# A change to a kernel

A Trainium2 kernel in raw Bass. Each change is traced through the code before it is run; then its result is given, and at the end why.

## The inputs

From the reference program:

~~~python
kernel_name = 'mk_adaln_d1_jaxref_r8_20db4c'
~~~

The reference program's inputs, by name, type and shape:

~~~text
L0_attn_x: float32 [4, 1024, 128]
L0_attn_in_ln_w: float32 [128]
L0_attn_in_ln_b: float32 [128]
L0_attn_q_ln_w: float32 [128]
L0_attn_q_ln_b: float32 [128]
L0_attn_k_ln_w: float32 [128]
L0_attn_k_ln_b: float32 [128]
L0_attn_out_ln_w: float32 [128]
L0_attn_out_ln_b: float32 [128]
L0_attn_W_in: float32 [128, 512]
L0_attn_W_out: float32 [256, 128]
L0_attn_Wq: float32 [128, 256]
L0_attn_bq: float32 [256]
L0_attn_Wk: float32 [128, 256]
L0_attn_bk: float32 [256]
L0_attn_smear_factor: float32 [16]
L0_attn_log_scale: float32 [16]
L0_ffn_Wg: float32 [8, 128]
L0_ffn_W1: float32 [8, 512, 128]
L0_ffn_b1: float32 [8, 512]
L0_ffn_W2: float32 [8, 128, 512]
L0_ffn_b2: float32 [8, 128]
L0_c: float32 [4, 128]
L0_wmod: float32 [128, 768]
~~~

## The kernel

This version passes the check below. Parts that the changes do not touch are left out, as marked.

~~~python
import math
from contextlib import ExitStack
import numpy as np
import concourse.bass as bass
from concourse import mybir
F32 = mybir.dt.float32
BF16 = mybir.dt.bfloat16
I32 = mybir.dt.int32
U32 = mybir.dt.uint32
ALU = mybir.AluOpType
ACT = mybir.ActivationFunctionType
AX = mybir.AxisListType
B, L, D = 4, 1024, 128
P = 128
NC = L // P
NT = B * NC
DE = 256
H = 16
DH = DE // H
HD = H // 2
E, HID = 8, 512
VW = DH + 1
HV = 8 * VW
EPS = 1e-5
BEHIND = 2
AHEAD = 2
REGION = B * L + P
XROWS = E * REGION + P
XW = D + 2
FT = (2 * B * L + E * (P - 1)) // P
RING = 8
AFF = 8
KNOWN = 6
FT1 = -(-(2 * B * P * KNOWN - E * (P - 1)) // P)
FT2 = FT - FT1
SEG = 2 * E
C_ID = 0
C_PM = C_ID + P
C_WQ = C_PM + 2
C_BM = C_WQ + P
C_LAM = C_BM + 2 * HV
C_WK = C_LAM + 2
C_TRI = C_WK + HD
C_ONE = C_TRI + P
C_IOTA = C_ONE + P
C_REG = C_IOTA + E
C_TAU = C_REG + E
C_ROW = C_TAU + FT
C_PAD = C_ROW + 2 * B
C_MASK = C_PAD + 1
C_N = C_MASK + H * P
SM_C = 0
SM_COL = SM_C + B
SM_HV = SM_COL + 6
SM_WG = SM_HV + 2 * H
SM_B1 = SM_WG + E
SM_N = SM_B1 + 4 * E
def slot(h):
    return 4 * (h % 8 // 2) + 2 * (h // 8) + h % 2
# ... lines 60 to 74 left out
        own = (t // DH)[:, None] == np.arange(8)[None, :].repeat(VW, 1)
# ... lines 76 to 88 left out
def until(eng, sem, value):
    if isinstance(value, int) and value <= 0:
        return
    eng.wait_ge(sem, value)
def build(nc, x, small, weights, rows, W_out, W1T, W2T, b2, wmod, consts, out):
    ctx = ExitStack()
    with ctx:
        def sb(name, shape, dt=F32):
            return ctx.enter_context(nc.sbuf_tensor(name, shape, dt))
        def psum(name, banks=1):
            return ctx.enter_context(nc.psum_tensor(name, [P, banks * 512], F32))
        def sem(name):
            return ctx.enter_context(nc.semaphore(name))
# ... lines 102 to 104 left out
        cst = sb("cst", [P, C_N])
        ident = cst[:, C_ID:C_ID + P]
# ... lines 107 to 119 left out
        deps = sb("deps", [P, H])
# ... lines 121 to 127 left out
        st = sb("st", [P, B, 6])
        mv = sb("mv", [P, AHEAD, B, 2])
        seen = sb("seen", [P, 3])
        seen_a = sb("seen_a", [P, 3])
        euler = sb("euler", [P, B])
        ve = sb("ve", [P, AHEAD, B])
        rstd = sb("rstd", [P, AHEAD, B])
        work = sb("work", [P, 4, B, D])
        ya, yb, sq, zt = (work[:, i, :, :] for i in range(4))
        qk = sb("qk", [P, 2 * DE])
        mx = sb("mx", [P, 2 * H])
        ex = sb("ex", [P, 2 * DE])
        sm = sb("sm", [P, 2, 2 * H])
        rs = sb("rs", [P, H])
        rk = sb("rk", [P, 2, H])
        k1 = sb("k1", [P, DE])
        k2 = sb("k2", [P, DE])
        kf = sb("kf", [P, 2, DE])
        kp = sb("kp", [P, B, DE])
        kw = sb("kw", [P, P])
        vs = sb("vs", [P, 2, H, VW])
        ps_ = sb("ps_", [P, B, DE])
        ep = sb("ep", [P, B, DE])
        qeo = sb("qeo", [P, 2, 2, 2, P])
        qT = sb("qT", [P, 2, 2 * P])
        qw = sb("qw", [P, 2, P])
        kT = sb("kT", [P, 2, P])
        Pm = sb("Pm", [P, H, P])
        state = sb("state", [P, B, H, 32])
        own_kv = sb("own_kv", [P, H, VW])
        oT = sb("oT", [P, 4, P])
        den = sb("den", [P, 2, H])
        epsq = sb("epsq", [P, 2, H])
        av = sb("av", [P, DE])
        gg = sb("gg", [P, DE])
        gT = sb("gT", [P, 2, P])
        nst = sb("nst", [P, 4, 6])
        nmv = sb("nmv", [P, 4, 2])
        nve = sb("nve", [P, 4])
        nmean = sb("nmean", [P, 4])
        nrs = sb("nrs", [P, 4])
        nshift = sb("nshift", [P, 4])
        nt = sb("nt", [P, 4, D])
        np_ = sb("np", [P, 3, D])
        aff = y_all[:, 4:4 + 3 * AFF, :].rearrange("p (u k) d -> p u k d", k=3)
# ... lines 173 to 216 left out
        def plan(width):
            nonlocal plan_at
            plan_at += width
            return wmod_sb[0:1, plan_at - width:plan_at]
# ... lines 221 to 224 left out
        cum2 = plan(4 * SEG).rearrange("p (i e) -> p i e", e=SEG)
        pad_i = cB[0:1, 3, 0:E + 1].bitcast(I32)
        xt = state[:, :, :, :].rearrange("p b h w -> p (b h w)")[:, 0:RING * XW].rearrange("p (u w) -> p u w", u=RING)
        ys = kp[:, :, :].rearrange("p b (u d) -> p (b u) d", d=D)
        X = nc.dram_tensor("expert_in", (XROWS, XW), F32).ap()
        Y = nc.dram_tensor("expert_out", (2 * NT * P, D), F32).ap()
        SS = psum("SS", 2)
        S0, S1 = SS[:, 0:512], SS[:, 512:]
        PA, PV, TD, TA, O, M = (psum(n) for n in ("PA", "PV", "TD", "TA", "O", "M"))
        S = (S0, S1)
        names = ("w w_k w_c w_mod w_modr w_mask w_out w_wo x_in0 x_in1 x_in2 sigE sigR ce cr cb mp mc mcb mg fold bp bc1 half_ok g1 "
                 "a_st a_mv a_ve a_rs a_y a_m a_st2 a_mv2 a_ve2 a_rs2 a_z a_zT a_za "
                 "pqk pvp mx vv vp d e ep1 sp sum r rk eq k2 ka kb k1 kf kw tq tk qT qt qw kt sc pm o u s1 st "
                 "oc g dn av gg tg gt y yc "
                 "b_out n_st n_mv n_ve n_rs n_yt n_xt n_x n_at n_zt n_pr n_af n_zT n_za "
                 "ww wb init c_r c_hT c_hs c_lg c_l c_m8 c_i8 c_if c_pk "
                 "c_us c_gap c_e2 c_w c_ps c_pl c_cnt c_di c_id c_sc0 c_sc1 c_sc2 "
                 "tile meta padd "
                 "f_xp f_xT f_ws f_m1 f_h f_m2 f_yb f_y o_v o_x "
                 + " ".join(f"f_xt{u} f_sc{u}" for u in range(RING)) + " " + " ".join(f"o_ld{c}" for c in range(NC)))
        s = {n: sem("s_" + n) for n in names.split()}
        block = ctx.enter_context(nc.Block())
        def bcast(ap, n):
            return ap.unsqueeze(2).to_broadcast([ap.shape[0], ap.shape[1], n])
        def expert_of(eng, t):
            at = meta_i[0:1, 1, t:t + 1] if isinstance(t, int) else meta_i[0:1, 1, bass.ds(t, 1)]
            return eng.value_load(at, min_val=0, max_val=E - 1)
        def tiles(n):
            every = ((0, n - 3, 0, "x"), (1, n - 2, 0, "y"), (2, n + 8, 4 * AHEAD, "a"), (3, n + 7, 4 * AHEAD, "z"))
            return [(i, m, m - lo, k) for i, m, lo, k in every if lo <= m < NT]
        def norms(n):
            return sum(len(tiles(i)) for i in range(n + 1))
        def affine_range(n):
            these = [i for i, _, _, _ in tiles(n) if i < 3]
            return (these[0], these[-1] + 1) if these else None
        def norm_input(i, m):
            if i == 3:
                return aff[:, (m - 3) % AFF, 2, :]
            return y_all[:, m % 4, :] if i == 1 else x_all[:, m, :]
        def h_tile(m):
            return aff[:, m % AFF, 0, :]
        def h_chunk(g):
            return aff[:, 4 * g % AFF:4 * g % AFF + 4, 0, :]
        def routed(c):
            return not isinstance(c, int) or c >= BEHIND
        def z_there(n):
            return not isinstance(n, int) or 4 * AHEAD <= n + 6 < NT
        def carried(n):
            return min(n, NT - B)
        heads = lambda ap: ap.rearrange("p (h f) -> p h f", f=DH)
        def outputs(c):
            if c < NC // 2:
                return y_all[:, 8 * c:8 * c + 8, :]
            at = 8 * (c - NC // 2) * D
            return w1T[:, at:at + 2 * B * D].rearrange("p (r d) -> p r d", d=D)
        def output(c, choice):
            return outputs(c).rearrange("p (b k) d -> p b k d", k=2)[:, :, choice, :]
        @block.sync
        def _(sp):
            def load_x(c):
                sp.dma_start(x_all[:, 4 * c:4 * c + 4, :],
                             x[:, c * P:(c + 1) * P, :].rearrange("b p d -> p b d")).then_inc(s[f"x_in{min(c, AHEAD)}"], 16)
            load_x(0)
            sp.dma_start(wraw[:, :], weights).then_inc(s["w"], 16)
            sp.dma_start(cst[:, 0:C_MASK], consts[:, 0:C_MASK]).then_inc(s["w_k"], 16)
            load_x(1)
            sp.dma_start(bqk[:, :], rows[:, 0:2 * DE]).then_inc(s["w_k"], 16)
            sp.dma_start(cst[:, C_MASK:], consts[:, C_MASK:]).then_inc(s["w_mask"], 16)
            sp.dma_start(wo_sb[:, :, :], W_out.rearrange("(h k) d -> k h d", h=2)).then_inc(s["w_wo"], 16)
            sp.dma_start(rowst[:, :], rows[:, 2 * DE:]).then_inc(s["w_out"], 16)
            for c in range(2, NC):
                load_x(c)
            def shift(c, b):
                n = c * 4 + b
                done = n + 1
                until(sp, s["k2"], done)
                sp.dma_start(kp[1:113, b, :], k2[0:112, :]).then_inc(s["ka"], 16)
                sp.dma_start(kp[113:128, b, :], k2[112:127, :]).then_inc(s["ka"], 16)
                if c < NC - 1:
                    until(sp, s["kf"], done)
                    sp.dma_start(kp[0:1, b, :], k2[127:128, :]).then_inc(s["kb"], 16)
            for b in range(B):
                shift(0, b)
# ... lines 308 to 313 left out
            def fetch(t):
                r = sp.value_load(meta_i[0:1, 0, t:t + 1], min_val=0, max_val=XROWS - P)
                u, turn = t % RING, t // RING
                until(sp, s[f"f_sc{u}"], 16 * turn)
                sp.dma_start(xt[:, u, :], X[bass.ds(r, P), :]).then_inc(s[f"f_xt{u}"], 16)
            sp.wait_ge(s["meta"], 1)
            sp.wait_ge(s["o"], NT)
            sp.wait_ge(s["st"], 2 * (NT - B))
            for i in range(2):
                sp.wait_ge(s[f"c_sc{i}"], 128 * KNOWN // 2)
# ... lines 324 to 337 left out
        def _(act):
# ... lines 339 to 345 left out
            act.activation(hexp[:, :], hv[:, 0, :], ACT.Exp, scale=-1.0).then_inc(s["sigE"], 1)
            act.activation(deps[:, :], hv[:, 1, :], ACT.Exp, scale=2.0).then_inc(s["sigE"], 1)
            act.wait_ge(s["mp"], 1)
            act.copy(mod[:, 0:2, 0:2 * D], S0[:, :].rearrange("p (b d) -> p b d", b=2)).then_inc(s["mc"], 1)
            act.wait_ge(s["w_k"], 32)
            def take_rest(b):
                act.wait_ge(s["mp"], b + 3)
                act.copy(mod[:, b, 2 * D:], (O, M, S0, S1)[b][:, :]).then_inc(s["mcb"], 1)
            def first_z(c):
                act.wait_ge(s["a_zT"], c + 1)
                act.activation(zT_all[:, c * 512:(c + 1) * 512], TA[:, :], ACT.Identity, bias=1.0).then_inc(s["a_za"], 1)
            def exponential(n):
                until(act, s["d"], n + 1)
                until(act, s["tq"], n)
                until(act, s["k1"], n)
                until(act, s["sum"], n)
                act.activation(ex[:, :], qk[:, :], ACT.Exp).then_inc(s["e"], 1)
            def values(n, b):
                until(act, s["pvp"], n + 1)
                until(act, s["u"], carried(n - 1))
                until(act, s["o"], n - 1)
                act.copy(vs[:, b % 2, :, 0:DH], heads(PV[:, 0:DE])).then_inc(s["vv"], 1)
                until(act, s["sp"], n - 3)
                act.copy(ps_[:, b, :], PV[:, DE:]).then_inc(s["vp"], 1)
                act.activation(ep[:, b, :], PV[:, DE:], ACT.Tanh, scale=0.5).then_inc(s["vp"], 1)
                until(act, s["vp"], 2 * n + 2)
                act.activation(ep[:, b, :], ep[:, b, :], ACT.Identity, bias=1.0).then_inc(s["ep1"], 1)
            def keys(n):
                until(act, s["tk"], n + 1)
                until(act, s["sc"], 4 * n)
                act.copy(kT[:, :, :], TD[:, 2 * P:].rearrange("p (i t) -> p i t", i=2)).then_inc(s["kt"], 1)
            def outputs_T(n):
                until(act, s["o"], n + 1)
                until(act, s["g"], n)
                act.copy(oT[:, :, :], O[:, :]).then_inc(s["oc"], 1)
            def queries(n, b):
                until(act, s["tq"], n + 1)
                until(act, s["qw"], n - 1)
                until(act, s["o"], n - 1)
                act.copy(qT[:, b % 2, :], TD[:, 0:2 * P]).then_inc(s["qT"], 1)
                until(act, s["qT"], n + 1)
                for par in range(2):
                    act.activation(qeo[:, b % 2, :, par, :], qT[:, b % 2, :].rearrange("p (i t) -> p i t", i=2), ACT.Copy,
                                   scale=cst[:, C_PM + par:C_PM + par + 1]).then_inc(s["qt"], 1)
            def normalise(n):
                until(act, s["n_rs"], 2 * n + 2)
                until(act, s["n_pr"], n)
                for i, m, count, k in tiles(n):
                    if k == "z":
                        until(act, s["n_zT"], count)
                    act.activation(nt[:, i, :], norm_input(i, m), ACT.Identity, bias=nshift[:, i:i + 1],
                                   scale=nrs[:, i:i + 1]).then_inc(s[f"n_{k}t"], 1)
            def take_h(g):
                until(act, s["c_hT"], g + 1)
                act.copy(hTs, PV[:, :]).then_inc(s["c_hs"], 1)
            def rows_of(g):
                until(act, s[f"c_sc{g % 2}"], 128 * (g // 2))
                until(act, s["n_af"], 4 * g + 7)
                act.copy(rows_at[g % 2][:, :, :, 0:D],
                         h_chunk(g).unsqueeze(2).to_broadcast([P, B, 2, D])).then_inc(s["c_r"], 1)
            def weigh(g):
                until(act, s["c_gap"], g + 1)
                act.activation(e2[:, :], gap[:, :], ACT.Exp).then_inc(s["c_e2"], 1)
# ... lines 409 to 455 left out
            def pad_region(e):
                r = act.value_load(pad_i[0:1, e:e + 1], min_val=0, max_val=XROWS - P)
                act.dma_start(X[bass.ds(r, P), :], pad[:, :]).then_inc(s["padd"], 16)
# ... lines 459 to 467 left out
            def expert(t):
                u = t % RING
                e = expert_of(act, t)
                until(act, s["f_m1"], t + 1)
                until(act, s["f_m2"], t - 1)
                for k in range(4):
                    act.activation(hT[:, u % 2, k, :], S[u % 2][:, k * P:(k + 1) * P], ACT.Gelu,
                                   bias=smallt[:, bass.ds(e * 4 + k + SM_B1, 1)]).then_inc(s["f_h"], 1)
# ... lines 476 to 498 left out
        def _(pool):
# ... lines 500 to 507 left out
            def keys(n):
                until(pool, s["rk"], n + 1)
                until(pool, s["kb"], min(n, NT - B) * 16)
                if n > NT - B:
                    until(pool, s["kf"], n)
                pool.tensor_tensor(heads(k2[:, :]), heads(ex[:, DE:]), bcast(rk[:, 1, :], DH),
                                   ALU.mult).then_inc(s["k2"], 1)
                until(pool, s["kf"], n)
                pool.tensor_tensor(heads(k1[:, :]), heads(ex[:, DE:]), bcast(rk[:, 0, :], DH),
                                   ALU.mult).then_inc(s["k1"], 1)
            def silu(n, b):
                until(pool, s["ep1"], n + 1)
                pool.tensor_tensor(ps_[:, b, :], ps_[:, b, :], ep[:, b, :], ALU.mult).then_inc(s["sp"], 1)
            def norm_power(n):
                lo, hi = tiles(n)[0][0], tiles(n)[-1][0] + 1
                until(pool, s["n_ve"], 2 * n + 2)
                pool.tensor_tensor(nrs[:, lo:hi], nve[:, lo:hi], half[:, lo:hi], ALU.pow).then_inc(s["n_rs"], 1)
                until(pool, s["n_rs"], 2 * n + 1)
                pool.tensor_tensor(nshift[:, lo:hi], nmean[:, lo:hi], nrs[:, lo:hi], ALU.mult).then_inc(s["n_rs"], 1)
            on = lambda k, lo=0: not isinstance(k, int) or lo <= k < NT
            def affine_products(n, b):
                if (span := affine_range(n)) is None:
                    return
                lo, hi = span
                for i, m, count, k in tiles(n):
                    if k != "z":
                        until(pool, s[f"n_{k}t"], count + 1)
                pool.tensor_tensor(np_[:, lo:hi, :], nt[:, lo:hi, :], grow[:, b, lo:hi, :], ALU.mult).then_inc(s["n_pr"], 1)
# ... lines 536 to 550 left out
            def send(g, i):
                at, choice, b = g % 2, i // B, i % B
                if i == 0:
                    until(pool, s["c_di"], g + 1)
                landed = s["c_sc2"] if g >= KNOWN else s[f"c_sc{at}"]
                pool.indirect_dma_start(
                    X, bass.IndirectOffsetOnAxis(ap=desti[:, at, choice, b:b + 1], axis=0),
                    rows_at[at][:, b, choice, :], None).then_inc(landed, 16)
            SENDS = {0: (0, 1, 2), 1: (3, 4, 5), 2: (6, 7)}
            def sends(c, b):
                if c > 0 and routed(c - 1):
                    for i in SENDS.get(b, ()):
                        send(c - 1 - BEHIND, i)
                if c == NC - 1 and b == 3:
                    for i in range(6):
                        send(KNOWN - 1, i)
            def gate(n, b):
                until(pool, s["av"], n + 1)
                until(pool, s["sp"], n + 1)
                until(pool, s["tg"], n)
                pool.tensor_tensor(gg[:, :], av[:, :], ps_[:, b, :], ALU.mult).then_inc(s["gg"], 1)
            def step(c, b):
# ... lines 573 to 576 left out
                if c < NC - 1:
                    until(pool, s["kf"], n + 1)
                    until(pool, s["u"], n)
                    pool.tensor_tensor(heads(kw[:, :]), heads(kf[:, b % 2, 0:P]), bcast(cst[:, C_WK:C_WK + HD], DH),
                                       ALU.mult).then_inc(s["kw"], 1)
                if n > 0:
                    gate(n - 1, (b - 1) % B)
# ... lines 584 to 603 left out
            def weigh(g):
                until(pool, s["c_gap"], g + 1)
                pool.tensor_tensor(e2[:, :], euler[:, :], gap[:, :], ALU.pow).then_inc(s["c_e2"], 1)
            def scatter(t):
                u = t % RING
                until(pool, s["f_y"], t + 1)
                pool.indirect_dma_start(
                    Y, bass.IndirectOffsetOnAxis(ap=xt[:, u, D + 1:D + 2].bitcast(I32), axis=0),
                    ys[:, u, :], None, bounds_check=2 * NT * P - 1, oob_is_err=False).then_inc(s[f"f_sc{u}"], 16)
            for i in range(6):
                send(NC - 2, i)
# ... lines 615 to 627 left out
        def _(dve):
            dve.memset(vs[:, :, :, :], 1.0).then_inc(s["g1"], 1)
            dve.memset(state[:, :, :, :], 0.0).then_inc(s["g1"], 1)
            def layernorm_sums(c, source, st_done, mv_done, ve_done):
                for b in range(B):
                    dve.bn_stats(st[:, b, :], source(b)).then_inc(s[st_done], 1)
                dve.wait_ge(s[st_done], c * 4 + 4)
                for b in range(B):
                    dve.bn_aggr(mv[:, c, b, :], st[:, b, :]).then_inc(s[mv_done], 1)
                dve.wait_ge(s[mv_done], c * 4 + 4)
                dve.tensor_scalar_add(ve[:, c, :], mv[:, c, :, 1], EPS).then_inc(s[ve_done], 1)
            def first_norm(c, dst):
                dve.wait_ge(s["a_rs"], c + 1)
                for b in range(B):
                    dve.tensor_scalar(dst[:, b, :], x_all[:, c * 4 + b, :], mv[:, c, b, 0:1], rstd[:, c, b:b + 1],
                                      ALU.subtract, ALU.mult).then_inc(s["a_y"], 1)
            def modulate_chunk(c, src):
                dve.wait_ge(s["a_y"], c * 4 + 4)
                dve.tensor_tensor(yb[:, :, :], src[:, :, :], mod[:, :, D:2 * D], ALU.mult).then_inc(s["a_m"], 1)
                dve.wait_ge(s["a_m"], 2 * c + 1)
                dve.tensor_tensor(src[:, :, :], yb[:, :, :], mod[:, :, 0:D], ALU.add).then_inc(s["a_m"], 1)
                dve.wait_ge(s["a_m"], 2 * c + 2)
                layernorm_sums(c, lambda b: src[:, b, :], "a_st2", "a_mv2", "a_ve2")
            def second_norm(c, src):
                dve.wait_ge(s["a_rs2"], c + 1)
                until(dve, s["a_zT"], c)
                for b in range(B):
                    dve.tensor_scalar(zt[:, b, :], src[:, b, :], mv[:, c, b, 0:1], rstd[:, c, b:b + 1],
                                      ALU.subtract, ALU.mult).then_inc(s["a_z"], 1)
# ... lines 657 to 660 left out
            dve.wait_ge(s["cr"], 1)
            dve.reciprocal(cE[:, :], cR[:, :]).then_inc(s["cr"], 1)
            dve.wait_ge(s["cr"], 2)
            dve.wait_ge(s["w_c"], 16)
            dve.tensor_tensor(cS[:, :], cE[:, :], cT, ALU.mult).then_inc(s["cr"], 1)
            dve.wait_ge(s["cr"], 3)
            dve.tensor_copy(cB[:, :, :], bcast(cS[:, :], P)).then_inc(s["cb"], 1)
            first_norm(0, ya)
            dve.wait_ge(s["w"], 16)
# ... lines 670 to 679 left out
            dve.wait_ge(s["sigE"], 2)
            dve.tensor_scalar_add(sig[:, 0, :], hexp[:, :], 1.0).then_inc(s["sigR"], 1)
            dve.wait_ge(s["sigR"], 1)
            dve.reciprocal(sig[:, 1, :], sig[:, 0, :]).then_inc(s["sigR"], 1)
            dve.wait_ge(s["sigR"], 2)
            dve.tensor_scalar(sig[:, 0, :], sig[:, 1, :], -1.0, 1.0, ALU.mult, ALU.add).then_inc(s["sigR"], 1)
            dve.tensor_scalar_mul(deps[:, :], deps[:, :], EPS).then_inc(s["sigR"], 1)
            second_norm(0, ya)
            dve.wait_ge(s["bp"], 1)
# ... lines 689 to 693 left out
                dve.scalar_tensor_tensor(w, src[:, :], 1.0 / D, w, ALU.mult, ALU.add).then_inc(s["bc1"], 1)
            dve.wait_ge(s["x_in1"], 16)
            layernorm_sums(1, lambda b: x_all[:, 4 + b, :], "a_st", "a_mv", "a_ve")
            first_norm(1, sq)
            def front1(n, b):
                until(dve, s["pqk"], n + 1)
                dve.tensor_reduce(mx[:, :], heads(PA[:, :]), AX.X, ALU.max).then_inc(s["mx"], 1)
                until(dve, s["mx"], n + 1)
                until(dve, s["e"], n)
                dve.tensor_tensor(heads(qk[:, :]), heads(PA[:, :]), bcast(mx[:, :], DH), ALU.subtract).then_inc(s["d"], 1)
            def front2(n, b):
                until(dve, s["e"], n + 1)
                dve.tensor_reduce(sm[:, b % 2, :], heads(ex[:, :]), AX.X, ALU.add).then_inc(s["sum"], 1)
                until(dve, s["sum"], n + 1)
                dve.reciprocal(rs[:, :], sm[:, b % 2, H:]).then_inc(s["r"], 1)
                until(dve, s["r"], n + 1)
                until(dve, s["k1"], n)
                dve.tensor_tensor(rk[:, :, :], sig[:, :, :], rs[:, :].unsqueeze(1).to_broadcast([P, 2, H]),
                                  ALU.mult).then_inc(s["rk"], 1)
            def query_sums(n, b):
                until(dve, s["sum"], n + 1)
                until(dve, s["dn"], 2 * (n - 1))
                dve.tensor_tensor(epsq[:, b % 2, :], deps[:, :], sm[:, b % 2, 0:H], ALU.mult).then_inc(s["eq"], 1)
            def front3(n, b):
                until(dve, s["k1"], n + 1)
                until(dve, s["ka"], n * 32 + 32)
                until(dve, s["kb"], n * 16 - 48)
                if isinstance(n, int) and n == 0:
                    dve.wait_ge(s["half_ok"], 3)
                until(dve, s["u"], carried(n - 1))
                until(dve, s["tk"], n - 1)
                dve.tensor_tensor(kf[:, b % 2, :], k1[:, :], kp[:, b, :], ALU.add).then_inc(s["kf"], 1)
            def back(n, b):
                until(dve, s["g"], n + 1)
                until(dve, s["eq"], n + 1)
                G = M[:, :].rearrange("p (h w) -> p h w", w=32)
                dve.tensor_tensor(den[:, 0, :], G[:, :, DH], epsq[:, b % 2, :], ALU.add).then_inc(s["dn"], 1)
                until(dve, s["dn"], 2 * n + 1)
                dve.reciprocal(den[:, 1, :], den[:, 0, :]).then_inc(s["dn"], 1)
                until(dve, s["dn"], 2 * n + 2)
                until(dve, s["gg"], n)
                dve.tensor_tensor(heads(av[:, :]), G[:, :, 0:DH], bcast(den[:, 1, :], DH), ALU.mult).then_inc(s["av"], 1)
            def queries(n, b):
                until(dve, s["qT"], n + 1)
                until(dve, s["o"], n - 1)
                dve.tensor_tensor(qw[:, b % 2, :], qT[:, b % 2, 0:P], cst[:, C_WQ:C_WQ + P], ALU.mult).then_inc(s["qw"], 1)
            def masked(n, pair):
                until(dve, s["sc"], n * 4 + 2 * pair + 2)
                until(dve, s["o"], n)
                lo = 8 * pair
                mask = cst[:, C_MASK + lo * P:C_MASK + (lo + 8) * P].rearrange("p (h i) -> p h i", i=P)
                dve.tensor_tensor(Pm[:, lo:lo + 8, :], SS[:, :].rearrange("p (h i) -> p h i", i=P), mask,
                                  ALU.mult).then_inc(s["pm"], 1)
            def carry(n, b):
                until(dve, s["s1"], n + 1)
                until(dve, s["o"], n + 1)
                for half_ in range(2):
                    own = state[:, b, 8 * half_:8 * half_ + 8, 0:VW]
                    dve.scalar_tensor_tensor(own, own, cst[:, C_LAM + half_:C_LAM + half_ + 1],
                                             own_kv[:, 8 * half_:8 * half_ + 8, :], ALU.mult, ALU.add).then_inc(s["st"], 1)
            def products(n):
                until(dve, s["u"], n + 1)
                until(dve, s["st"], 2 * n)
                dve.tensor_tensor(own_kv[:, :, :], M[:, 0:2 * HV].rearrange("p (h w) -> p h w", w=VW),
                                  cst[:, C_BM:C_BM + 2 * HV].rearrange("p (h w) -> p h w", w=VW),
                                  ALU.mult).then_inc(s["s1"], 1)
            def affine(n, b):
                lo, hi = affine_range(n)
# ... lines 762 to 770 left out
                until(dve, s["n_x"], min(n - 2, NT - 1))
                dve.tensor_tensor(aff[:, at, lo:hi, :], np_[:, lo:hi, :], move[:, b, lo:hi, :], ALU.add).then_inc(s["n_af"], 1)
                if n - 2 < NT:
                    until(dve, s["n_af"], n + 1)
                    xm = x_all[:, n - 2, :]
                    dve.tensor_tensor(xm, xm, aff[:, at, 1, :], ALU.add).then_inc(s["n_x"], 1)
            def step(c, b):
                n = c * 4 + b
                nxt = (b + 1) % B
                masked(n, 0)
                if n > 0:
                    back(n - 1, (b - 1) % B)
                if n + 1 < NT:
                    query_sums(n + 1, nxt)
                if b == 1 and c == NC - 1:
                    rank(c - BEHIND)
                masked(n, 1)
                if n + 2 < NT:
                    front1(n + 2, (b + 2) % B)
                if n + 1 < NT:
                    queries(n + 1, nxt)
                    front3(n + 1, nxt)
                if 0 < n <= NT - B:
                    carry(n - 1, (b - 1) % B)
                if c < NC - 1:
                    products(n)
# ... lines 797 to 853 left out
            def take_logits(g):
                until(dve, s["c_lg"], g + 1)
                dve.tensor_copy(lg[:, :, :].rearrange("p b e -> p (b e)"), PV[:, 0:B * E]).then_inc(s["c_l"], 1)
            def rank(g):
                until(dve, s["c_l"], g + 1)
                for b in range(B):
                    dve.max(m8[:, b, :], lg[:, b, :]).then_inc(s["c_m8"], 1)
                until(dve, s["c_m8"], g * 4 + 4)
                dve.tensor_tensor(gap[:, :], m8[:, :, 1], m8[:, :, 0], ALU.subtract).then_inc(s["c_gap"], 1)
# ... lines 863 to 875 left out
            def take_places(g):
                until(dve, s["c_ps"], g + 1)
                dve.tensor_tensor(posb[:, :, :], PV[:, 0:B * E].rearrange("p (b e) -> p b e", e=E),
                                  count[:, :].unsqueeze(1).to_broadcast([P, B, E]), ALU.add).then_inc(s["c_pl"], 1)
                until(dve, s["c_pl"], 5 * g + 1)
                dve.tensor_tensor(count[:, :], count[:, :], PV[:, B * E:(B + 1) * E], ALU.add).then_inc(s["c_cnt"], 1)
            def settle(g):
# ... lines 883 to 885 left out
                dve.tensor_tensor(posr[:, :, :], posb[:, :, :],
                                  cst[:, C_REG:C_REG + E].unsqueeze(1).to_broadcast([P, B, E]), ALU.add).then_inc(s["c_pl"], 1)
                until(dve, s[f"c_sc{g % 2}"], 128 * (g // 2))
                until(dve, s["c_w"], 3 * g + 1)
                dve.reciprocal(rows[:, :, 0, D], e3[:, :]).then_inc(s["c_w"], 1)
                dve.tensor_copy(rows[:, :, :, D + 1].bitcast(I32), ids[:, :, :]).then_inc(s["c_id"], 1)
                until(dve, s["c_pl"], 5 * g + 2)
# ... lines 893 to 897 left out
                until(dve, s["c_id"], g + 1)
                dve.tensor_scalar_add(ids[:, :, :], ids[:, :, :], float(2 * B))
                until(dve, s["c_pl"], 5 * g + 4)
                dve.tensor_reduce(dest[:, :, :], prod[:, :, :, :], AX.X, ALU.add).then_inc(s["c_pl"], 1)
                until(dve, s["c_pl"], 5 * g + 5)
                until(dve, s["c_w"], 3 * g + 3)
                until(dve, s["c_r"], g + 1)
                dve.tensor_copy(desti[:, g % 2, :, :], dest[:, :, :]).then_inc(s["c_di"], 1)
            dve.wait_ge(s["g1"], 2)
            front1(0, 0)
            modulate_chunk(1, sq)
            front2(0, 0)
            query_sums(0, 0)
            for i, dst in enumerate((grow, move)):
                dve.tensor_copy(dst[:, :, 2, :], mod[:, :, (1 - i) * D:(2 - i) * D]).then_inc(s["init"], 1)
            second_norm(1, sq)
            dve.memset(count[:, :], 0.0).then_inc(s["init"], 1)
            dve.tensor_copy(ids[:, :, :].rearrange("p b c -> p (b c)"), cst[:, C_ROW:C_ROW + 2 * B]).then_inc(s["init"], 1)
            dve.tensor_copy(tri[:, :], cst[:, C_TRI:C_TRI + P]).then_inc(s["init"], 1)
            dve.tensor_copy(one[:, :], cst[:, C_ONE:C_ONE + P]).then_inc(s["init"], 1)
            queries(0, 0)
            front1(1, 1)
            front3(0, 0)
            front2(1, 1)
            dve.wait_ge(s["x_in2"], 16 * (NC - AHEAD))
            dve.wait_ge(s["w_mask"], 16)
            dve.wait_ge(s["init"], 6)
            for c in range(NC):
                for b in range(B):
                    step(c, b)
                    if c == 0 and b == 0:
# ... lines 929 to 931 left out
                        dve.memset(pad[:, 0:D + 1], 0.0).then_inc(s["init"], 1)
                        dve.tensor_copy(pad[:, D + 1:].bitcast(I32), cst[:, C_PAD:C_PAD + 1]).then_inc(s["init"], 1)
                        dve.memset(pad_i[:, :], E * REGION).then_inc(s["init"], 1)
                        dve.memset(base[:, SEG:], float(E * REGION)).then_inc(s["init"], 1)
                        dve.wait_ge(s["mg"], 18)
            tau = cst[0:1, C_TAU:C_TAU + FT]
            def first_list():
# ... lines 939 to 956 left out
                dve.tensor_tensor(gn1[:, :, :], ge1[:, :, :], jump1[:, :].unsqueeze(1).to_broadcast([1, FT1, E]),
                                  ALU.mult).then_inc(s["tile"], 1)
                dve.tensor_reduce(meta[:, 0, 0:FT1], ge1[:, :, :], AX.X, ALU.add).then_inc(s["tile"], 1)
                dve.wait_ge(s["tile"], 14)
                dve.tensor_reduce(meta[:, 1, 0:FT1], gn1[:, :, :], AX.X, ALU.add).then_inc(s["tile"], 1)
                dve.tensor_scalar_min(meta_i[:, 1, 0:FT1], meta[:, 0, 0:FT1], float(E - 1)).then_inc(s["tile"], 1)
                dve.wait_ge(s["tile"], 16)
# ... lines 964 to 967 left out
            def second_list(part):
                done_at = lambda k: dve.wait_ge(s["tile"], 17 + k)
                if part == 0:
                    dve.wait_ge(s["c_cnt"], NC)
                    dve.tensor_tensor(pad_f[:, :], count[0:1, :], cst[0:1, C_REG:C_REG + E], ALU.add).then_inc(s["tile"], 1)
                    dve.tensor_scalar_add(upto[:, 0:E], known[:, :], float(P - 1)).then_inc(s["tile"], 1)
                    dve.tensor_scalar_add(upto[:, E:], count[0:1, :], float(P - 1)).then_inc(s["tile"], 1)
# ... lines 975 to 1009 left out
                if part == 4:
                    dve.tensor_tensor(gn2[:, :, :], ge2[:, :, :], jump2[:, :].unsqueeze(1).to_broadcast([1, FT2, SEG]),
                                      ALU.mult).then_inc(s["tile"], 1)
                    dve.tensor_reduce(meta[:, 0, FT1:], ge2[:, :, :], AX.X, ALU.add).then_inc(s["tile"], 1)
                    done_at(27)
                if part == 5:
                    dve.tensor_reduce(meta[:, 1, FT1:], gn2[:, :, :], AX.X, ALU.add).then_inc(s["tile"], 1)
                    dve.tensor_scalar(meta[:, 2, FT1:], meta[:, 0, FT1:], float(E), -float(E), ALU.is_ge,
                                      ALU.mult).then_inc(s["tile"], 1)
# ... lines 1019 to 1030 left out
            def stage_weights(t):
                u = t % RING
                until(dve, s["f_m1"], t - 3)
                dve.tensor_copy(w1s[:, u % 4, :], w1T[:, bass.ds(experts[t] * HID, HID)]).then_inc(s["f_ws"], 1)
            def stage_rows(t):
                u = t % RING
                until(dve, s["f_xp"], t + 1)
                dve.tensor_copy(xT[:, u % 4, :], (TA, TD)[u % 2][:, 0:P]).then_inc(s["f_xT"], 1)
            def gated(t):
                u, turn = t % RING, t // RING
                until(dve, s["f_m2"], t + 1)
                until(dve, s[f"f_sc{u}"], 16 * turn)
                dve.tensor_tensor(ys[:, u, :], (O, M)[u % 2][:, 0:D], b2_bc[:, bass.ds(experts[t] * D, D)],
                                  ALU.add).then_inc(s["f_yb"], 1)
                if t + 4 == FT1:
                    dve.wait_ge(s["meta"], 3)
                if t + 4 < FT:
                    experts[t + 4] = expert_of(dve, t + 4)
                until(dve, s["f_yb"], t + 1)
                dve.tensor_scalar_mul(ys[:, u, :], ys[:, u, :], xt[:, u, D:D + 1]).then_inc(s["f_y"], 1)
# ... lines 1051 to 1059 left out
            dve.wait_ge(s["ww"], 32)
            dve.wait_ge(s["pvp"], NT)
            for t in range(4):
                experts[t] = expert_of(dve, t)
# ... lines 1064 to 1108 left out
        def _(pe):
# ... lines 1110 to 1123 left out
            def first_transposes(c):
                pe.wait_ge(s["a_z"], c * 4 + 4)
                until(pe, s["a_za"], c)
                for b in range(B):
                    ins = pe.transpose(TA[:, b * P:(b + 1) * P], zt[:, b, :], ident)
                ins.then_inc(s["a_zT"], 1)
            pe.wait_ge(s["w_k"], 32)
            first_transposes(0)
            def h_transposes(g):
                until(pe, s["n_af"], 4 * g + 7)
                for b in range(B):
                    ins = pe.transpose(PV[:, b * P:(b + 1) * P], h_tile(4 * g + b), ident)
                ins.then_inc(s["c_hT"], 1)
            def logits(g):
                until(pe, s["c_hs"], g + 1)
                for b in range(B):
                    ins = pe.matmul(PV[:, b * E:(b + 1) * E], hTs[:, b * P:(b + 1) * P], wgT[:, :], start=True, stop=True)
                ins.then_inc(s["c_lg"], 1)
            def places(g):
                until(pe, s["c_us"], g + 1)
                for b in range(B + 1):
                    for a in range(min(b + 1, B)):
                        ins = pe.matmul(PV[:, b * E:(b + 1) * E], (tri if a == b else one)[:, :],
                                        used[:, a * E:(a + 1) * E], start=a == 0, stop=a == min(b, B - 1))
                ins.then_inc(s["c_ps"], 1)
            def front_qk(n, b):
                until(pe, s["d"], n)
                pe.matmul(PA[:, :], zT_all[:, n * P:(n + 1) * P], wcat[:, 0:512], start=True, stop=True).then_inc(s["pqk"], 1)
            def front_vp(n, b):
                until(pe, s["vp"], 2 * n)
                pe.matmul(PV[:, :], zT_all[:, n * P:(n + 1) * P], wcat[:, 512:], start=True, stop=True).then_inc(s["pvp"], 1)
            def queries(n):
                until(pe, s["e"], n + 1)
                until(pe, s["qT"], n)
                for i in range(2):
                    ins = pe.transpose(TD[:, i * P:(i + 1) * P], ex[:, i * P:(i + 1) * P], ident)
                ins.then_inc(s["tq"], 1)
            def scores(n, b, j):
                until(pe, s["pm"], n * 2 + j // 2)
                if isinstance(n, int) and n == 0 and j == 0:
                    pe.wait_ge(s["mcb"], B)
                r = 32 * j
                for half_ in range(2):
                    ins = pe.matmul(S[j % 2][:, half_ * 256:(half_ + 1) * 256], kT[r:r + 32, half_, :],
                                    qeo[r:r + 32, b % 2, half_, :, :], start=True, stop=True)
                ins.then_inc(s["sc"], 1)
            def values(n, b, j):
                until(pe, s["pm"], n * 2 + j % 2 + 1)
# ... lines 1172 to 1179 left out
                rhs = qT[:, b % 2, P:] if half_ else qw[:, b % 2, :]
                pe.matmul(oj, lhsT, rhs, start=True, stop=False, skip_group_check=True)
                for i in range(4):
                    h = 4 * j + i
                    ins = pe.matmul(oj[32 * i:32 * i + VW, :], vs[:, b % 2, h, :], Pm[:, slot(h), :],
                                    start=False, stop=True, tile_position=(0, 32 * i), skip_group_check=True)
                if j == 3:
                    ins.then_inc(s["o"], 1)
            def g_back(n):
                until(pe, s["oc"], n + 1)
                until(pe, s["s1"], carried(n + 1))
                until(pe, s["av"], n)
                for j in range(4):
                    ins = pe.transpose(M[:, j * P:(j + 1) * P], oT[:, j, :], ident)
                ins.then_inc(s["g"], 1)
            def t_gate(n):
                until(pe, s["gg"], n + 1)
                until(pe, s["yc"], n)
                if z_there(n + 1):
                    until(pe, s["n_zt"], n)
                    pe.transpose(TA[:, 384:512], nt[:, 3, :], ident).then_inc(s["n_zT"], 1)
                for i in range(2):
                    ins = pe.transpose(TA[:, i * P:(i + 1) * P], gg[:, i * P:(i + 1) * P], ident)
                ins.then_inc(s["tg"], 1)
            def out_proj(n):
                until(pe, s["gt"], n + 1)
                if z_there(n + 1):
                    until(pe, s["n_za"], n)
                for i in range(2):
                    ins = pe.matmul(TA[:, 256:256 + D], gT[:, i, :], wo_sb[:, i, :], start=i == 0, stop=i == 1)
                ins.then_inc(s["y"], 1)
            def keys(n, b):
                until(pe, s["kf"], n + 1)
                until(pe, s["qT"], n + 1)
                until(pe, s["kt"], n)
                for i in range(2):
                    ins = pe.transpose(TD[:, (2 + i) * P:(3 + i) * P], kf[:, b % 2, i * P:(i + 1) * P], ident)
                ins.then_inc(s["tk"], 1)
            def products(n, b):
                until(pe, s["kw"], n + 1)
                until(pe, s["av"], n)
                for i in range(2):
                    ins = pe.matmul(M[:, i * HV:(i + 1) * HV], kf[:, b % 2, P:] if i else kw[:, :],
                                    vs[:, b % 2, 8 * i:8 * i + 8, :], start=True, stop=True)
                ins.then_inc(s["u"], 1)
# ... lines 1225 to 1274 left out
            for b in range(B):
                pe.matmul((O, M, S0, S1)[b][:, :], cB[:, b, :], wmod_sb[:, 2 * D:], start=True, stop=True).then_inc(s["mp"], 1)
            queries(0)
            front_qk(1, 1)
            keys(0, 0)
            front_vp(1, 1)
            for c in range(NC):
                for b in range(B):
                    step(c, b)
            pe.wait_ge(s["vp"], 2 * NT)
            pe.wait_ge(s["c_cnt"], KNOWN)
            h_transposes(NC - 2)
# ... lines 1287 to 1296 left out
            def x_transpose(t):
                u = t % RING
                until(pe, s[f"f_xt{u}"], 16 * (t // RING) + 16)
                until(pe, s["f_xT"], t - 1)
                pe.transpose((TA, TD)[u % 2][:, 0:P], xt[:, u, 0:D], ident).then_inc(s["f_xp"], 1)
            def up(t):
                u = t % RING
                until(pe, s["f_xT"], t + 1)
                until(pe, s["f_ws"], t + 1)
                until(pe, s["f_h"], 4 * (t - 1))
                for k in range(4):
                    ins = pe.matmul(S[u % 2][:, k * P:(k + 1) * P], w1s[:, u % 4, k * P:(k + 1) * P], xT[:, u % 4, :],
                                    start=True, stop=True)
                ins.then_inc(s["f_m1"], 1)
            def down(t):
                e, u = expert_of(pe, t), t % RING
                until(pe, s["f_h"], 4 * (t + 1))
                until(pe, s["f_yb"], t - 1)
                y = (O, M)[u % 2][:, 0:D]
                for k in range(4):
                    ins = pe.matmul(y, hT[:, u % 2, k, :], w2T[:, bass.ds(e * HID + k * P, P)], start=k == 0, stop=k == 3)
                ins.then_inc(s["f_m2"], 1)
# ... lines 1319 to 1340 left out
def kernel(**inputs):
# ... lines 1342 to 1362 left out
    for name, a in laid.items():
        a = _np.ascontiguousarray(a)
        arrays[f"in_{name}_dram"] = a
        args.append(nc.dram_tensor(f"in_{name}_dram", a.shape, _mybir.dt.from_np(a.dtype), kind="ExternalInput").ap())
    out = nc.dram_tensor("out_0_dram", (B, L, D), F32, kind="ExternalOutput").ap()
# ... lines 1368 to 1371 left out
~~~

## The check

Each version is built for the chip and then run in the instruction-level simulator with its race detector on. The run must end, and the outputs must be finite and agree with the reference within bounds. A version can fail by a data race, a semaphore race, a deadlock, NaN or inf, wrong values, a read of memory that it has not written, or a refusal by the build. The simulator fills memory that was never written with NaN and refuses most reads of bytes that still belong to an earlier tile.

## Change 1, to the kernel above

~~~diff
--- before.py
+++ after.py
@@ -137,7 +137,8 @@
         qk = sb("qk", [P, 2 * DE])
         mx = sb("mx", [P, 2 * H])
         ex = sb("ex", [P, 2 * DE])
-        sm = sb("sm", [P, 2, 2 * H])
+        sm = sb("sm", [P, H])
+        epsk = sb("epsk", [P, HD])
         rs = sb("rs", [P, H])
         rk = sb("rk", [P, 2, H])
         k1 = sb("k1", [P, DE])
@@ -156,8 +157,7 @@
         state = sb("state", [P, B, H, 32])
         own_kv = sb("own_kv", [P, H, VW])
         oT = sb("oT", [P, 4, P])
-        den = sb("den", [P, 2, H])
-        epsq = sb("epsq", [P, 2, H])
+        den = sb("den", [P, H])
         av = sb("av", [P, DE])
         gg = sb("gg", [P, DE])
         gT = sb("gT", [P, 2, P])
@@ -234,7 +234,7 @@
         S = (S0, S1)
         names = ("w w_k w_c w_mod w_modr w_mask w_out w_wo x_in0 x_in1 x_in2 sigE sigR ce cr cb mp mc mcb mg fold bp bc1 half_ok g1 "
                  "a_st a_mv a_ve a_rs a_y a_m a_st2 a_mv2 a_ve2 a_rs2 a_z a_zT a_za "
-                 "pqk pvp mx vv vp d e ep1 sp sum r rk eq k2 ka kb k1 kf kw tq tk qT qt qw kt sc pm o u s1 st "
+                 "pqk pvp mx vv vp d e ep1 sp sum eps r rk k2 ka kb k1 kf kw tq tk qT qt qw kt sc pm o u s1 st "
                  "oc g dn av gg tg gt y yc "
                  "b_out n_st n_mv n_ve n_rs n_yt n_xt n_x n_at n_zt n_pr n_af n_zT n_za "
                  "ww wb init c_r c_hT c_hs c_lg c_l c_m8 c_i8 c_if c_pk "
@@ -380,8 +380,7 @@
                 act.copy(oT[:, :, :], O[:, :]).then_inc(s["oc"], 1)
             def queries(n, b):
                 until(act, s["tq"], n + 1)
-                until(act, s["qw"], n - 1)
-                until(act, s["o"], n - 1)
+                until(act, s["g"], n - 1)
                 act.copy(qT[:, b % 2, :], TD[:, 0:2 * P]).then_inc(s["qT"], 1)
                 until(act, s["qT"], n + 1)
                 for par in range(2):
@@ -703,17 +702,14 @@
                 dve.tensor_tensor(heads(qk[:, :]), heads(PA[:, :]), bcast(mx[:, :], DH), ALU.subtract).then_inc(s["d"], 1)
             def front2(n, b):
                 until(dve, s["e"], n + 1)
-                dve.tensor_reduce(sm[:, b % 2, :], heads(ex[:, :]), AX.X, ALU.add).then_inc(s["sum"], 1)
+                until(dve, s["r"], n)
+                dve.tensor_reduce(sm[:, :], heads(ex[:, DE:]), AX.X, ALU.add).then_inc(s["sum"], 1)
                 until(dve, s["sum"], n + 1)
-                dve.reciprocal(rs[:, :], sm[:, b % 2, H:]).then_inc(s["r"], 1)
+                dve.reciprocal(rs[:, :], sm[:, :]).then_inc(s["r"], 1)
                 until(dve, s["r"], n + 1)
                 until(dve, s["k1"], n)
                 dve.tensor_tensor(rk[:, :, :], sig[:, :, :], rs[:, :].unsqueeze(1).to_broadcast([P, 2, H]),
                                   ALU.mult).then_inc(s["rk"], 1)
-            def query_sums(n, b):
-                until(dve, s["sum"], n + 1)
-                until(dve, s["dn"], 2 * (n - 1))
-                dve.tensor_tensor(epsq[:, b % 2, :], deps[:, :], sm[:, b % 2, 0:H], ALU.mult).then_inc(s["eq"], 1)
             def front3(n, b):
                 until(dve, s["k1"], n + 1)
                 until(dve, s["ka"], n * 32 + 32)
@@ -725,18 +721,15 @@
                 dve.tensor_tensor(kf[:, b % 2, :], k1[:, :], kp[:, b, :], ALU.add).then_inc(s["kf"], 1)
             def back(n, b):
                 until(dve, s["g"], n + 1)
-                until(dve, s["eq"], n + 1)
                 G = M[:, :].rearrange("p (h w) -> p h w", w=32)
-                dve.tensor_tensor(den[:, 0, :], G[:, :, DH], epsq[:, b % 2, :], ALU.add).then_inc(s["dn"], 1)
-                until(dve, s["dn"], 2 * n + 1)
-                dve.reciprocal(den[:, 1, :], den[:, 0, :]).then_inc(s["dn"], 1)
-                until(dve, s["dn"], 2 * n + 2)
+                dve.reciprocal(den[:, :], G[:, :, DH]).then_inc(s["dn"], 1)
+                until(dve, s["dn"], n + 1)
                 until(dve, s["gg"], n)
-                dve.tensor_tensor(heads(av[:, :]), G[:, :, 0:DH], bcast(den[:, 1, :], DH), ALU.mult).then_inc(s["av"], 1)
+                dve.tensor_tensor(heads(av[:, :]), G[:, :, 0:DH], bcast(den[:, :], DH), ALU.mult).then_inc(s["av"], 1)
             def queries(n, b):
-                until(dve, s["qT"], n + 1)
+                until(dve, s["tq"], n + 1)
                 until(dve, s["o"], n - 1)
-                dve.tensor_tensor(qw[:, b % 2, :], qT[:, b % 2, 0:P], cst[:, C_WQ:C_WQ + P], ALU.mult).then_inc(s["qw"], 1)
+                dve.tensor_tensor(qw[:, b % 2, :], TD[:, 0:P], cst[:, C_WQ:C_WQ + P], ALU.mult).then_inc(s["qw"], 1)
             def masked(n, pair):
                 until(dve, s["sc"], n * 4 + 2 * pair + 2)
                 until(dve, s["o"], n)
@@ -780,8 +773,6 @@
                 masked(n, 0)
                 if n > 0:
                     back(n - 1, (b - 1) % B)
-                if n + 1 < NT:
-                    query_sums(n + 1, nxt)
                 if b == 1 and c == NC - 1:
                     rank(c - BEHIND)
                 masked(n, 1)
@@ -907,7 +898,11 @@
             front1(0, 0)
             modulate_chunk(1, sq)
             front2(0, 0)
-            query_sums(0, 0)
+            own = cst[:, C_BM:C_BM + 2 * HV].rearrange("p (h w) -> p h w", w=VW)[:, :, DH]
+            dve.wait_ge(s["sigR"], 4)
+            dve.tensor_tensor(epsk[:, :], own[:, 0:HD], deps[:, 0:HD], ALU.mult).then_inc(s["eps"], 1)
+            for b in range(B):
+                dve.tensor_tensor(state[:, b, HD:, DH], own[:, HD:], deps[:, HD:], ALU.mult).then_inc(s["eps"], 1)
             for i, dst in enumerate((grow, move)):
                 dve.tensor_copy(dst[:, :, 2, :], mod[:, :, (1 - i) * D:(2 - i) * D]).then_inc(s["init"], 1)
             second_norm(1, sq)
@@ -1155,6 +1150,7 @@
             def queries(n):
                 until(pe, s["e"], n + 1)
                 until(pe, s["qT"], n)
+                until(pe, s["qw"], n)
                 for i in range(2):
                     ins = pe.transpose(TD[:, i * P:(i + 1) * P], ex[:, i * P:(i + 1) * P], ident)
                 ins.then_inc(s["tq"], 1)
@@ -1190,8 +1186,11 @@
                 until(pe, s["s1"], carried(n + 1))
                 until(pe, s["av"], n)
                 for j in range(4):
-                    ins = pe.transpose(M[:, j * P:(j + 1) * P], oT[:, j, :], ident)
-                ins.then_inc(s["g"], 1)
+                    pe.transpose(M[:, j * P:(j + 1) * P], oT[:, j, :], ident)
+                until(pe, s["eps"], B + 1)
+                G = M[:, :].rearrange("p (h w) -> p h w", w=32)
+                pe.matmul(G[:, 0:HD, DH], qT[:, n % 2, 0:P], epsk[:, :], start=False, stop=True,
+                          skip_group_check=True).then_inc(s["g"], 1)
             def t_gate(n):
                 until(pe, s["gg"], n + 1)
                 until(pe, s["yc"], n)
~~~

### Trace

1. The hunks, in order.
- `sm` becomes `[P, H]`, `epsk [P, HD]` is new, `den` becomes `[P, H]`, and `epsq` goes.
- Semaphore `eq` goes and `eps` comes.
- ACT `queries`: the waits on `qw` and `o` at n-1 become one wait on `g` at n-1, before the write of `qT[:, b % 2, :]`.
- DVE `front2`: sums only the key half of `ex`, after a new wait on `r` at n. `query_sums` goes.
- DVE `back`: one reciprocal straight from `G[:, :, DH]` in bank M. `dn` now counts 1 per trip.
- DVE `queries`: reads `TD[:, 0:P]` in PSUM after `tq`, not `qT` after `qT`.
- DVE `step` and prologue: the `query_sums` calls go. One write of `epsk` and four of `state[:, b, HD:, DH]` come, giving `eps` = 5.
- PE `queries`: new wait on `qw` at n.
- PE `g_back`: after four transposes into M, one matmul with `start=False` adds to columns `G[:, 0:HD, DH]` and signals `g`.

2. Shapes. `own` is `cst[...]` viewed as h by 17, taken at index 16, so `[P, 16]`. The halves `own[:, 0:8]` and `deps[:, 0:8]` match `epsk [P, 8]`. `own[:, 8:]` matches `state[:, b, 8:, 16]`, `[P, 8]`. The matmul has lhsT `[128, 128]`, rhs `[128, 8]` and out `[128, 8]`, at stride 32 floats from column 16: columns 16, 48, ..., 240, all in one bank. Here the strided output only costs speed. SBUF shrinks: `sm` loses 48 floats, `den` 16, `epsq` 32, and `epsk` adds 8.

3. Does the new algebra give the old denominator? The old one was `G[:, :, DH] + deps * sum(exp q)` per head. For heads 0 to 7, qT rows 0:128 times `own * deps` is intended to give that sum, if the left-out constant fill makes `own` the block membership mask; the printed line `(t // DH)[:, None] == np.arange(8)` fits. For heads 8 to 15 the seed sits in `state`, multiplied with `qT[:, b % 2, P:]`. It persists only if `C_LAM + 1` holds 1; the filling line is left out. The plan holds only if the matmul really adds to the transposed column.

4. Setup order. `deps` is scaled by EPS by the fourth `sigR` increment (three on `sig`, one on `deps`), and `dve.wait_ge(s["sigR"], 4)` precedes the new reads. The `state` memset is covered by `dve.wait_ge(s["g1"], 2)` just above `front1(0, 0)`. `epsk` is read by PE after `until(pe, s["eps"], B + 1)`, which is 5, equal to 1 + 4 increments. `carry(0)` runs in DVE step 1 after `back(0)`, whose wait on `g` >= 1 follows that PE wait. The seeds precede every `pm` increment in the VectorE queue, which is strict FIFO by the Trainium skill's ScalarE/VectorE queue statement, and PE `values` opens with `until(pe, s["pm"], n * 2 + j % 2 + 1)`.

5. `sm` now has one slot. Trip n: `until(dve, s["r"], n)` proves reciprocal n-1 has read it before reduce n writes. `sum` at n+1 then guards the read. At n = 0 the wait is skipped. At n = 31 it needs 31 increments, which exist. ACT's wait on `sum` at n still protects `ex` from the reduce. The query half of `ex` is read by the PE transposes, which ACT covers with `tq` at n. This closes.

6. `den` and `dn`. Reciprocal n waits for nothing on `av` of n-1. Through `g` >= n+1, PE waited `until(pe, s["av"], n)`, so `av` n-1 has read `den`. `dn` at n+1 is met by exactly one increment per trip. Closed.

7. The `qT` slot. Trip n = 2 writes slot 0 after `g` >= 1. That increment is on the new matmul of trip 0, the last PE reader of slot 0, following `oc`, hence `o`. DVE no longer reads `qT`. Could the wait on `g` hang? DVE `front3(n+1)` already follows `back(n-1)`, which needs `g` >= n, so PE's `keys(n+1)` already lay behind `g_back(n-1)`. ACT's placing of `outputs_T` against `queries` is in the left-out step; no cycle is shown.

8. TD. PE `queries(n)` rewrites columns 0:256 after `qT` >= n and `qw` >= n. PE `keys(n)` writes columns 256:512 after `kf` >= n+1, and `front3` is issued after `queries` on DVE, so the TD read is behind it. The bytes are ordered.

9. Can DVE and ACT both read bank TD at once? ACT `act.copy(qT..., TD[:, 0:2 * P])` waits `tq` >= n+1 and so does the DVE product. No printed wait separates them. The Trainium skill's PSUM page counts read against read on the same bank and quadrant as a collision on hardware. Whether the check reports two reads is not shown by any printed line. This remains a possible fault, dependent on timing.

10. M in `g_back`. For trip 0, `products` writes M columns 0:136 and 136:272 with `start=True`, leaving written-bits on columns 136:272 at least. Then four fp32 transposes cover columns 0:512. The `av` values read from `G` must be the transposed `oT` alone. Were the transposes without the first-matmul flag and able to add, columns 136:272 would hold `oT` plus the key-value products, and the passing version would be wrong. So each transpose overwrites, for fp32 likely because it begins its own group.

11. What bits remain for the new matmul? By the Trainium skill's PSUM page, a first-flag write clears the bits of the entire 2 KiB bank on its quadrants and then sets those of its own columns. After j = 0, bits are set on 0:128; after j = 1, only 128:256; after j = 2, only 256:384; after j = 3, only 384:512. The new output uses columns 16 to 240. Their bits are clear, cleared last by j = 3. With `start=False` a clear bit means overwrite.

12. Consequence at n = 0. `G[:, 0, 16]` held head 0's attention denominator; after the matmul it holds only `deps * sum(exp q)`, a factor EPS = 1e-5 times exp terms. The same happens to heads 0 to 7 on every trip up to n = 31. Heads 8 to 15 keep their transposed column. `back` takes the reciprocal of a small positive number, so `av` for half the heads is scaled far too large but finite. Nothing later restores the lost denominator.

13. Contrast with `values`: its `start=False` matmuls follow a `start=True` matmul on the same `oj`, with no flagged write elsewhere in O in between, so their bits are set. In `g_back` the three later transposes intervene, and `skip_group_check=True` does not change bits.

14. Weighing. The lost denominator occurs on every schedule and every trip. The double read of TD is possible and may not be reported. The ACT order is unseen. The forecast is finite wrong values, with a bank conflict in TD as the next candidate.

Verdict before the run: it gives wrong values (chance of passing: 27 in 100).

### Result

The version failed with a data race.

~~~text
PsumBankConflict: PSUM bank conflict (core 0): Activation READ(TD) and the earlier DVE READ(TD) both use PSUM bank 4, partitions 0-31, and nothing orders them: the earlier instruction is DVE instruction #95 and engine Activation is only synchronized with DVE instructions through #90.
Prior Instruction I-7162 : DVE TensorTensor wait:S[s_tq]>=1 out=[dt.float32@qw_set:[[256, 128], [1, 128]]] in=[dt.float32@TD_set:[[512, 128], [1, 128]], dt.float32@cst_set+130:[[2940, 128], [1, 128]]] op=AluOpType.mult  update:S[s_qw]++1
Current Instruction I-1338 : ACT TensorCopy wait:S[s_tq]>=1 out=[dt.float32@qT_set:[[512, 128], [1, 256]]] in=[dt.float32@TD_set:[[512, 128], [1, 256]]]  update:S[s_qT]++1
~~~

## Trying a fix

Step 9 found this race: ACT I-1338 and DVE I-7162, instruction #95, both wait only for `s_tq` >= 1 and read TD, bank 4; ACT is synchronized only through #90. Restoring DVE's `qT` wait orders them. Steps 11 and 12 show a second fault; per-block additions mend it.

~~~diff
--- before.py
+++ after.py
@@ -728,5 +728,5 @@
                 dve.tensor_tensor(heads(av[:, :]), G[:, :, 0:DH], bcast(den[:, :], DH), ALU.mult).then_inc(s["av"], 1)
             def queries(n, b):
-                until(dve, s["tq"], n + 1)
+                until(dve, s["qT"], n + 1)
                 until(dve, s["o"], n - 1)
                 dve.tensor_tensor(qw[:, b % 2, :], TD[:, 0:P], cst[:, C_WQ:C_WQ + P], ALU.mult).then_inc(s["qw"], 1)
@@ -1186,10 +1186,12 @@
                 until(pe, s["s1"], carried(n + 1))
                 until(pe, s["av"], n)
-                for j in range(4):
-                    pe.transpose(M[:, j * P:(j + 1) * P], oT[:, j, :], ident)
                 until(pe, s["eps"], B + 1)
                 G = M[:, :].rearrange("p (h w) -> p h w", w=32)
-                pe.matmul(G[:, 0:HD, DH], qT[:, n % 2, 0:P], epsk[:, :], start=False, stop=True,
-                          skip_group_check=True).then_inc(s["g"], 1)
+                for j in range(4):
+                    ins = pe.transpose(M[:, j * P:(j + 1) * P], oT[:, j, :], ident)
+                    if j < 2:
+                        ins = pe.matmul(G[:, 4 * j:4 * j + 4, DH], qT[:, n % 2, 0:P], epsk[:, 4 * j:4 * j + 4],
+                                        start=False, stop=True, skip_group_check=True)
+                ins.then_inc(s["g"], 1)
             def t_gate(n):
                 until(pe, s["gg"], n + 1)
~~~

`qT` at n+1 follows ACT's TD read, and PE's next write still waits for `qw`. Each four-column addition now meets bits just set by its own transpose; later transposes clear bits, not data. `g` still rises once, after both additions. The remaining risks are ACT's unseen order around its new `g` wait, and how the simulator sets bits for transposes. These are moderate. Chance of passing: 72 in 100.

The patched version passed the check.

The run confirms that the patched version passes, though it was not run on a chip. The `qT` hunk cures the race and gives up the overlap of the DVE product with ACT's copy; the product still reads TD. The `g_back` hunk was not tested alone: "Steps 11 and 12 show a second fault" claims too much, as those steps argue it and no run showed it. Ordering the two reads the other way, with ACT waiting for `qw`, was not tried.

## Why change 1 failed

The deciding rule is in the message and in the Trainium skill's PSUM page: two engines on one bank and quadrant need an order, even when both only read. Before the change, DVE read the SBUF copy `qT` after its semaphore, so within `queries` ACT was the only reader of those TD columns.

For the second fault, likely but not run, the rule is the same page's zero region. A flagged write clears the bits of the whole bank on its quadrants, not the data, and an unflagged matmul adds only where a bit is set. The patched `g_back` adds to each block before the next transpose clears its bits.

A chip would be harmed if the two reads overlap: the page measures ScalarE-read with VectorE-read as `PSUM_COLLISION`, status 1004, mostly with wrong data.

The trace in hindsight. Step 9 found the exact pair and cited the rule, then left it as "possible", because "Whether the check reports two reads is not shown by any printed line". The checker judges missing order, not timing: `until(dve, s["tq"], n + 1)` and `until(act, s["tq"], n + 1)` do not order the two reads, and the message says that nothing else does. The pair meets in trip 0, before any `g_back`, and outputs are compared only after the run ends. Step 14 therefore ranked the two in the wrong order.

Steps 10 to 12, on `start=False` after four transposes, were not tested, since the failing run stopped earlier. By the page's zero-region rule the argument holds. The patched version no longer has that pattern, and change 1 was never run with the `qT` hunk alone, so the pass does not prove that the old pattern gives wrong values. Step 7 left ACT's order unseen; the pass of the patched version shows no fault in it.

To carry over. When an operand moves from an SBUF copy to the PSUM bank it was copied from, check that the new reader is ordered with the engine that makes the copy. Two waits on the same producer's semaphore order neither read against the other, and two unordered reads of one bank and quadrant by different engines do conflict.
